# A change to a kernel

A Trainium2 kernel in raw Bass. Each change is traced through the code before it is run; then its result is given, and at the end why.

## The inputs

From the reference program:

~~~python
kernel_name = 'mk_adaln_attn_ffn_d1_seqx_r4_ed4c62'
~~~

The reference program's inputs, by name, type and shape:

~~~text
x: float32 [128, 64, 1024]
itok_B_0_15: int32 [128]
L0_cond_weights: float32 [16, 64, 64]
L0_attn_Wqkv: float32 [1024, 768]
L0_attn_bqkv: float32 [768]
L0_attn_Wo: float32 [256, 1024]
L0_attn_bo: float32 [1024]
L0_cond2_weight: float32 [16, 1024, 1024]
L0_ffn_W: float32 [1024, 1024]
L0_ffn_b: float32 [1024]
L0_ffn_A: float32 [64, 1024]
L0_ffn_B: float32 [1024, 64]
L0_ffn_gate_w: float32 [4, 1024]
L0_ffn_gate_b: float32 [4]
~~~

## The kernel

This version passes the check below. Parts that the changes do not touch are left out, as marked.

~~~python
from contextlib import ExitStack
import concourse.bass as bass
from concourse import mybir
F32, F16, I32 = mybir.dt.float32, mybir.dt.float16, mybir.dt.int32
ALU = mybir.AluOpType
ACT = mybir.ActivationFunctionType
AX = mybir.AxisListType
P = 128
S = 64
T = 1024
K = T // P
DH = 256
NC = 16
R = 64
RANKS = (8, 16, 32, 64)
G4 = len(RANKS)
RG = R + G4
BT = K * S
PT2 = 2 * BT
GR = 2 * PT2
RING = 4
PART = 2
STAGE = 2
UNIT = PART * T
TS = 4
PIECES = tuple((n, n + T // 2) for n in range(0, PART * T, T // 2))
NPC = len(PIECES)
KINDS = 7
A11, A12, A22, S1, S2, S3, S4 = range(KINDS)
B11, B21, B12, B22, T1, T2, T3, T4 = range(8)
NF, NSUM = 7, 11
TAIL = ((1, 1, 8), (0, 1, 9), (0, 0, 10), (1, 0, 11))
SX = 16.0
SZ = 4.0
SC = 16.0
SW = 256.0
SP = 256.0
SU = 32.0
SO = SZ * SU
SQ = SZ * SC
EXP_SCALE = 1.0 / (SQ * SQ * DH ** 0.5)
MASKED = -1.0e30
B_QK, B_V, B_O, B_F, NBIAS = 0, 4, 6, 14, 22
def wait(eng, sem, i, a, b):
    if isinstance(i, int):
        if a * i + b > 0:
            eng.wait_ge(sem, a * i + b)
    else:
        assert a + b > 0, "the first looped step would wait for nothing: peel it"
        eng.wait_ge(sem, a * i + b)
def build(nc, NB, x_in, ids_in, wc_in, wqkv_in, wo_in, w2_in, w_in, ag_in, bl_in, bias_in, gb_in, out, x1, ws, wk, wm):
    NP = NB // 2
    GA = NP // 2
    IA = GA // 2
    NSL, GB, IB = NP, GA, IA
    assert GA % RING == 0 and NB <= P
    HALF, NLOAD = NB // 2, NC + 1
    UNITS_A = NC * TS
    assert UNITS_A == NP and IA == 16
    FA = 8 * GA
    ctx = ExitStack()
    with ctx:
        def sb(name, shape, dt):
            return ctx.enter_context(nc.sbuf_tensor(name, shape, dt))
        def sem(name):
            return ctx.enter_context(nc.semaphore(name))
# ... lines 67 to 73 left out
        NQ = 3 * DH
# ... lines 75 to 88 left out
        OVER = 82 * P
        over = sb("over", [P, OVER], F16)
        used = [0]
        def carve_a(n, dt=F16):
            n16 = n if dt == F16 else 2 * n
            used[0] += n16
            assert used[0] <= OVER
            v = over[:, used[0] - n16:used[0]]
            return v if dt == F16 else v.bitcast(F32)
# ... lines 98 to 112 left out
        mix_f = xr[:, 3 * GR:3 * GR + T]
# ... lines 114 to 126 left out
        LOADED = (A11, A12, S2, S1, S3, S4, A22)
# ... lines 128 to 151 left out
        def carve(rows_, n):
            taken[0] += n
            assert taken[0] <= 2 * K * P
            return scratch[0:rows_, taken[0] - n:taken[0]]
        idc_i = sb("idc_i", [P, 1], I32)
        idr_i = sb("idr_i", [P, NB], I32)
# ... lines 158 to 175 left out
        E_, CNT, ONE, UPTO, USED = (per_c[:, n:n + 1] for n in range(5))
        START = [per_c[:, 5 + n:6 + n] for n in range(2)]
        VALID = [per_c[:, 7 + n:8 + n] for n in range(2)]
        KEY = [per_c[:, 9 + n:10 + n] for n in range(2)]
        AT = [per_c[:, 11 + n:12 + n] for n in range(2)]
        late = sb("late", [1, 2], F32)
        order = sb("order", [1, NB + NSL + 3 * NLOAD + 2], I32)
        SRC, NEED, COND, STREAM, AFTER = 0, NB, NB + NSL, NB + NSL + NLOAD, NB + NSL + 2 * NLOAD
        BEGIN = AFTER + NLOAD
        S_OWN, S_SLOT, S_COUNT, S_UPTO, S_KEYS, S_ROWKEYS, S_SEGMENTS = 3, 10, 11, 12, 23, 24, 40
        bank = [ctx.enter_context(nc.psum_tensor(f"bank{n}", [P, 512], F32)) for n in range(8)]
        zps = [[bank[0], bank[1]], [bank[2], bank[3]]]
        ZCOLS = ((0, 2 * DH), (2 * DH, 3 * DH))
# ... lines 189 to 191 left out
        mtps = bank[7][:, 2 * P:3 * P].bitcast(F16)
        s_ids, s_bias, s_gb = sem("ids_loaded"), sem("biases_loaded"), sem("gate_bias_loaded")
        s_x_first = sem("x_of_pair_0_loaded")
        s_unit = [sem(f"weight_unit_{n}_loaded") for n in ("even", "odd")]
        s_wuh, s_wul = sem("unit_piece_hi"), sem("unit_piece_lo")
        s_us = [sem(f"weight_unit_{n}_stored") for n in ("even", "odd")]
        s_pt = [sem(f"condition_part{t}_loaded") for t in range(TS)]
        s_wh, s_wl = sem("weight_hi_made"), sem("weight_lo_made")
        s_cst, s_pm0, s_zero = sem("constants_made"), sem("pool_memsets"), sem("zeros_made")
        s_bq = sem("scaled_biases")
        s_sort, s_sp = sem("sort_step"), sem("sort_products")
        s_order = sem("order_ready")
        s_x, s_slots = [sem("x_even_loaded"), sem("x_odd_loaded")], sem("first_slots_loaded")
        s_st = [sem("x1_even_stored"), sem("x1_odd_stored")]
        s_last = sem("x1_last_stored")
        s_out = [sem("out_even_stored"), sem("out_odd_stored")]
        s_wc = [sem(f"mix{n}_loaded") for n in range(4)]
        s_xh, s_xl = sem("x_hi"), sem("x_lo")
        s_z, s_zh, s_zl = sem("z_done"), sem("z_hi"), sem("z_lo")
        s_mf, s_mh, s_ml = sem("mixes_loaded"), sem("mixes_hi"), sem("mixes_lo")
        s_mst = sem("mixes_stored")
        s_mp, s_mph, s_mpl = sem("first_mixes_loaded"), sem("first_mixes_hi"), sem("first_mixes_lo")
        s_qk, s_qkh, s_qkl = sem("qk_done"), sem("qk_hi"), sem("qk_lo")
        s_s, s_sm, s_e = sem("scores_done"), sem("scores_masked"), sem("exp_done")
        s_r, s_p = sem("sum_inverted"), sem("probs_ready")
        s_t, s_pth, s_ptl = sem("probs_transposed"), sem("pt_hi"), sem("pt_lo")
        s_u, s_uh, s_ul = sem("u_done"), sem("u_hi"), sem("u_lo")
        s_o, s_oh, s_ol = sem("o_done"), sem("o_hi"), sem("o_lo")
        s_wb, s_wps = sem("ffn_block_loaded"), sem("ffn_block_stored")
        s_wpa, s_wph, s_wpl = sem("ffn_block_sum"), sem("ffn_block_hi"), sem("ffn_block_lo")
        s_kind = [sem(f"ffn_kind{n}_loaded") for n in range(KINDS)]
        s_bd, s_bdh = sem("lora_difference"), sem("lora_difference_hi")
        s_tf, s_th, s_tl = sem("t_summed"), sem("t_hi"), sem("t_lo")
# ... lines 225 to 247 left out
        NCH = len(chunks)
        s_chunk = [sem(f"chunk{n}_loaded") for n in range(NCH)]
        def qk_block(r, c):
            return qps[:, c * P:(c + 1) * P] if c < 2 else kps[r][:, (c - 2) * P:(c - 1) * P]
        def quarter_cols(g, h, j):
            return group_cols(g).rearrange("p (b n) -> p b n", b=4)[:, 2 * j:2 * j + 2, h * 4 * S:(h + 1) * 4 * S]
        def kind_tile(e, k, m, half):
            return kinds[e].rearrange("p (k m h n) -> p k m h n", k=4, m=4, h=2)[:, k, m, half, :]
        def group_cols(g, lo=0, n=GR):
            return xr[:, bass.ds((g % RING) * GR + lo, n)]
        def batch_view(i, q, b):
            v = group_cols(2 * i + q // 2, (q % 2) * PT2 + b * BT, BT)
            return v.rearrange("p (k s) -> p k s", k=K)
        def split_view(q, b, half):
            return xs[:, q % 2, :, half * P + b * S:half * P + (b + 1) * S]
        def chunk_view(g, m):
            return group_cols(g).rearrange("p (b k s) -> p b k s", b=4, k=K)[:, :, m, :]
        def y_sum(j, t):
            return yf[j].rearrange("p (k n) -> p k n", k=K)[:, 2 * t:2 * t + 2, :]
        def y_half(j, t, half):
            return yq[:, 2 * j + t // 2, 2 * (t % 2):2 * (t % 2) + 2, half, :]
        def t_sum(n):
            v = (tf, tf, yf[1][:, 0:4 * P], yf[0][:, 4 * P:8 * P])[n]
            return v.rearrange("p (k n) -> p k n", k=4)
        def group_before(i, u):
            if u == 1:
                return i, 0
            return None if isinstance(i, int) and i == 0 else (i - 1, 1)
        def out_share(q, n, last):
            if last and q >= 2:
                return [] if q == 2 else [2 * n, 2 * n + 1]
            return [4 * (q % 2) + n]
        def x_ready(eng, i, q, phase_b):
            u = (q // 2) % 2
            n = q // 4
            if phase_b and isinstance(i, int) and i == 0 and q < 2:
                eng.wait_ge(s_slots, 64)
            elif phase_b:
                wait(eng, s_x[u], i, 64, 16 * IA + 64 * (n + u))
            elif isinstance(i, int) and i == 0 and q == 0:
                eng.wait_ge(s_x_first, 16)
            else:
                wait(eng, s_x[u], i, 16, 16 * (n + 1))
        block = ctx.enter_context(nc.Block())
        @block.sync
        def _(sp):
            def load_x(i, u):
                sp.dma_start(group_cols(2 * i + u), x_in[bass.ds(2 * i + u, 1), :, :].rearrange("a p n -> (a p) n")
                             ).then_inc(s_x[u], 16)
            def load_mix(i, q):
                n = q % 4
# ... lines 299 to 302 left out
                for b in range(2):
                    e = sp.value_load(idr_i[0:1, bass.ds(8 * i + 2 * q + b, 1)], min_val=0, max_val=NC - 1)
                    sp.dma_start(mix[b * S:(b + 1) * S, n, :, :, b, :],
                                 wm[bass.ds(e, 1), :, :, :, :].rearrange("a c h t d -> (a c) h t d")
                                 ).then_inc(s_wc[n], 16)
                    sp.dma_start(mix[(1 - b) * S:(2 - b) * S, n, :, 0, b, :],
                                 wm[bass.ds(e, 1), :, :, 0, :].rearrange("a c h d -> (a c) h d")
                                 ).then_inc(s_wc[n], 16)
            def load_first_mix(q):
                for b in range(2):
                    e = sp.value_load(idr_i[0:1, bass.ds(2 * q + b, 1)], min_val=0, max_val=NC - 1)
                    src = wc_in[bass.ds(e, 1), :, :, :].rearrange("a c t d -> (a c) t d")
                    dst = mix_p[b * S:(b + 1) * S, q, :].rearrange("p (t d) -> p t d", t=2)[:, :, b * S:(b + 1) * S]
                    sp.dma_start(dst, src).then_inc(s_mp, 16)
                    again = mix_p[(1 - b) * S:(2 - b) * S, q, b * S:(b + 1) * S]
                    sp.dma_start(again, wc_in[bass.ds(e, 1), :, 0, :].rearrange("a c d -> (a c) d")).then_inc(s_mp, 16)
                sp.sem_inc(s_wc[q], 64)
            def load_chunk(n):
                src, dst, _, _ = chunks[n]
                sp.dma_start(dst, src).then_inc(s_chunk[n], 16)
            def store_x1(i, u):
                wait(sp, s_res, i, 16, 8 * (u + 1))
                sp.sem_inc(s_turn_sp, 1)
                sp.dma_start(x1[bass.ds(4 * (2 * i + u), 4), :, :].rearrange("b p n -> p b n"),
                             group_cols(2 * i + u).rearrange("p (b n) -> p b n", b=4)).then_inc(s_st[u], 16)
            def load_unit(i, q):
                src = w2_in[bass.ds(i, 1), :, q * UNIT:(q + 1) * UNIT].rearrange("a p n -> (a p) n")
                sp.dma_start(stage[:, q % 2, :], src).then_inc(s_unit[q % 2], 16)
            def store_unit(i, q):
                dst = ws[bass.ds(i, 1), :, q, :, :].rearrange("a p h n -> (a p) h n")
                sp.dma_start(dst, split_w[:, q % 2, :, :]).then_inc(s_us[q % 2], 16)
            def unit_turn(i, q, load=True):
                wait(sp, s_wul, i, 4 * NPC, NPC * (q - 1))
                sp.sem_inc(s_turn_sp, 1)
                if q < 2:
                    store_unit(i - 1, q + 2)
                else:
                    store_unit(i, q - 2)
                if load:
                    load_unit(i, q)
            def load_block(i):
                sp.dma_start(wst, w_in[bass.ds(i, 1), :, :].rearrange("a p n -> (a p) n")).then_inc(s_wb, 16)
            def store_block(i):
                wait(sp, s_wpl, i, 2, 2)
                sp.sem_inc(s_turn_sp, 1)
                sp.dma_start(wk[:, :, bass.ds(i, 1), :].rearrange("e p a n -> p e (a n)"),
                             wsp.rearrange("p e h n -> p e (h n)")).then_inc(s_wps, 16)
            def batches(i, u):
                return [sp.value_load(order[0:1, bass.ds(SRC + 4 * (2 * i + u) + b, 1)], min_val=0, max_val=NB - 1)
                        for b in range(4)]
            sp.dma_start(group_cols(0, 0, PT2), x_in[0, :, 0:PT2]).then_inc(s_x_first, 16)
            for n in range(2):
                load_chunk(n)
            sp.dma_start(bias[:, :], bias_in).then_inc(s_bias, 16)
            for n in range(2, 6):
                load_chunk(n)
            sp.wait_ge(s_ids, 32)
            sp.wait_ge(s_zero, 2)
            load_first_mix(0)
            for n in range(6, K):
                load_chunk(n)
            sp.dma_start(group_cols(0, PT2, PT2), x_in[0, :, PT2:GR]).then_inc(s_x[0], 16)
            load_first_mix(1)
            for n in range(2):
                sp.sem_inc(s_us[n], 16)
            load_unit(0, 0)
            load_x(0, 1)
            sp.dma_start(mix_f.rearrange("p (g n) -> p g n", g=8),
                         wc_in.rearrange("(g e) c t d -> (e c) g (t d)", e=2)).then_inc(s_mf, 16)
            load_unit(0, 1)
            for n in range(K, NCH):
                load_chunk(n)
            load_block(0)
            sp.wait_ge(s_ml, 1)
            sp.dma_start(wm.rearrange("(g e) c h t d -> (e c) g (h t d)", e=2),
                         mix_s.rearrange("p e h n -> p e (h n)")).then_inc(s_mst, 16)
            for h in range(2):
                sp.dma_start(gb[:, h, :], gb_in.to_broadcast([P, G4])).then_inc(s_gb, 16)
            def body(i, first=False, last=False):
                for u in range(2):
                    if not last:
                        wait(sp, s_st[u], i, 16, 0)
                        sp.sem_inc(s_turn_sp, 1)
                        wait(sp, s_x[u], i, 16, 16)
                        sp.sem_inc(s_turn_sp, 1)
                        load_x(i + 1, u)
# ... lines 389 to 416 left out
            def load_slots(i, u, rs):
                for b, r in enumerate(rs):
                    sp.dma_start(group_cols(2 * i + u, b * BT, BT),
                                 x1[bass.ds(r, 1), :, :].rearrange("a p n -> (a p) n")).then_inc(s_x[u], 16)
            def store_out(i, u):
                rs = batches(i, u)
                wait(sp, s_sum, i, 2 * NSUM, NSUM * (u + 1))
                sp.sem_inc(s_turn_sp, 1)
                for b, r in enumerate(rs):
                    sp.dma_start(out[bass.ds(r, 1), :, :].rearrange("a p n -> (a p) n"),
                                 group_cols(2 * i + u, b * BT, BT)).then_inc(s_out[u], 16)
            sp.wait_ge(s_st[1], 16 * (IA - 1))
            sp.wait_ge(s_st[0], 16 * IA)
# ... lines 430 to 439 left out
            def body_b(i, first=False, last=False):
                for u in range(2):
                    if not last:
                        rs = batches(i + 1, u)
                        wait(sp, s_out[u], i, 64, 0)
                        sp.sem_inc(s_turn_sp, 1)
                        wait(sp, s_x[u], i, 64, 16 * IA + 64 * u)
                        sp.sem_inc(s_turn_sp, 1)
                        load_slots(i + 1, u, rs)
# ... lines 449 to 457 left out
            for h, j, done_at in TAIL:
                sp.wait_ge(s_sum, NSUM * (GB - 1) + done_at)
                for b in (2 * j, 2 * j + 1):
                    sp.dma_start(out[bass.ds(rs[b], 1), :, h * 4 * S:(h + 1) * 4 * S].rearrange("a p n -> (a p) n"),
                                 group_cols(GB - 1, b * BT + h * 4 * S, 4 * S)).then_inc(s_out[1], 16)
            sp.wait_ge(s_out[0], 64 * IB)
            sp.wait_ge(s_out[1], 64 * (IB - 1) + 32 * len(TAIL))
        @block.gpsimd
        def _(pool):
# ... lines 467 to 492 left out
            def link(ins):
                done[0] += 1
                ins.then_inc(s_sort, 1)
                pool.wait_ge(s_sort, done[0])
# ... lines 497 to 545 left out
            PACE = 8
            def load_condition(n):
# ... lines 548 to 553 left out
                for t in range(TS):
                    if n == 0:
                        pool.wait_ge(s_z, PACE * (t + 1))
                    else:
                        pool.wait_ge(s_pt[t], 16 * n)
                        pool.wait_ge(s_c2, TS * after + t + 1)
                        pool.sem_inc(s_turn_pool, 1)
                    pool.dma_start(w2v[:, bass.ds(stream, 1), t, :, :].rearrange("p a h n -> p (a h n)"),
                                   ws[bass.ds(cond, 1), :, t, :, :].rearrange("a p h n -> (a p) (h n)")
                                   ).then_inc(s_pt[t], 16)
            def first_slots():
# ... lines 565 to 574 left out
                for b, r in enumerate(rs):
                    pool.dma_start(group_cols(0, b * BT, BT),
                                   x1[bass.ds(r, 1), :, :].rearrange("a p n -> (a p) n")).then_inc(s_slots, 16)
            pool.wait_ge(s_wl, K + 4)
            pool.wait_ge(s_order, 1)
# ... lines 580 to 586 left out
        def _(act):
            Copy, Iden = ACT.Copy, ACT.Identity
            def x_hi(i, q, phase_b=False):
                x_ready(act, i, q, phase_b)
                for b in range(2):
                    last = nc.scalar.activation(split_view(q, b, 0), batch_view(i, q, b), Copy, scale=SX)
                last.then_inc(s_xh, 1)
            def chunk_hi(n):
                _, src, hi, _ = chunks[n]
                act.wait_ge(s_chunk[n], 16)
                nc.scalar.activation(hi, src, Copy, scale=SW).then_inc(s_wh, 1)
            def first_mix_hi(q):
                act.wait_ge(s_mp, 64 * (q + 1))
                nc.scalar.activation(mix[:, q, 0, :, :, :].rearrange("p t b n -> p (t b n)"), mix_p[:, q, :], Copy,
                                     scale=SC).then_inc(s_mph, 1)
            def mixes_hi():
                act.wait_ge(s_mf, 16)
                nc.scalar.activation(mix_s[:, :, 0, :], mix_f.rearrange("p (e n) -> p e n", e=8), Copy,
                                     scale=SC).then_inc(s_mh, 1)
            act.dma_start(idr_i[:, :], ids_in.to_broadcast([P, NB])).then_inc(s_ids, 16)
            act.dma_start(idc_i[0:NB, :], ids_in.rearrange("a b -> b a")).then_inc(s_ids, 16)
            x_hi(0, 0)
            for n in range(K):
                chunk_hi(n)
            first_mix_hi(0)
            x_hi(0, 1)
            def unit_hi(i, q, pieces):
                for c in pieces:
                    if c == 0:
                        wait(act, s_unit[q % 2], i, 32, 16 * (q // 2) + 16)
                        wait(act, s_us[q % 2], i, 32, 16 * (q // 2))
                    lo, hi = PIECES[c]
                    nc.scalar.activation(split_w[:, q % 2, 0, lo:hi], stage[:, q % 2, lo:hi], Copy,
                                         scale=SW).then_inc(s_wuh, 1)
            def block_hi(i, q):
                if q == 1:
                    wait(act, s_wb, i, 16, 16)
                    wait(act, s_wps, i, 16, 0)
                    nc.scalar.activation(wsp[:, 0:3, 0, :], wst[:, 0:3 * P].rearrange("p (e n) -> p e n", e=3), Copy,
                                         scale=SW).then_inc(s_wph, 1)
                elif q == 2:
                    wait(act, s_wpa, i, 4, 4)
                    nc.scalar.activation(wsp[:, 3:7, 0, :], wtm.rearrange("p (e n) -> p e n", e=4), Copy,
                                         scale=SW).then_inc(s_wph, 1)
            def lora_hi():
                act.wait_ge(s_bd, 1)
                nc.scalar.activation(bd_h[:, :], bdf, Copy, scale=SW).then_inc(s_bdh, 1)
            def out_chunks(i, u, ms, phase_b=False):
                n0 = FA if phase_b else 0
                b0 = B_F if phase_b else B_O
                for m in ms:
                    x_ready(act, i, 2 * u + 1, phase_b)
                    split = (NP if phase_b else 0) + 2 * u + 2
                    wait(act, s_xl, i, 4, split)
                    if phase_b and m == 0:
                        act.sem_inc(s_turn_act, 1)
                    ring = chunk_view(2 * i + u, m)
                    nc.scalar.activation(ring, ring, Iden, bias=bias[:, b0 + m:b0 + m + 1]).then_inc(s_ft, 1)
            def z_hi(i, q):
                wait(act, s_z, i, 4, q + 1)
                for b in range(2):
                    at = slice(b * S, (b + 1) * S)
                    nc.scalar.activation(zs[at, q % 2, b, :], zps[q % 2][0][at, :], Copy,
                                         scale=SZ / (SX * SW)).then_inc(s_zh, 1)
                nc.scalar.activation(zvh[:, q % 2, :], zps[q % 2][1][:, 0:DH], Copy,
                                     scale=SZ / (SX * SW)).then_inc(s_zh, 1)
            def a_step(i, q, last=False):
                u, j = q // 2, q % 2
                before = group_before(i, u)
                def oo(n):
                    if before:
                        out_chunks(*before, out_share(q, n, last))
                    elif n % 2 == 1:
                        chunk_hi(K + 2 * q + n // 2)
                end = last and q == 3
                if end:
                    oo(0)
                else:
                    unit_hi(i, q, (0,))
                    oo(0)
                wait(act, s_qk, i, 4, q + 1)
                for c in range(4):
                    e = nc.scalar.activation(qkh[:, c, :], qk_block(q % 2, c), Iden, bias=biasq[:, c:c + 1])
                    if c % 2 == 1:
                        e.then_inc(s_qkh, 1)
                unit_hi(i, q, (0,) if end else (1, 2))
                if end:
                    oo(1)
                wait(act, s_sm, i, 4, q + 1)
                nc.scalar.activation(ex[:, :], sm[:, :], ACT.Exp, bias=soft[:, 0:1], scale=-1.0,
                                     accum_out=soft[:, 1:2]).then_inc(s_e, 1)
                if end:
                    oo(2)
                else:
                    unit_hi(i, q, (3,))
                if not (last and q >= 2):
                    x_hi(i, q + 2)
                wait(act, s_t, i, 4, q + 1)
                nc.scalar.copy(pth[:, :], chps[:, 0:P]).then_inc(s_pth, 1)
                if end:
                    unit_hi(i, q, (1, 2))
                if end:
                    oo(3)
                else:
                    oo(1)
                    oo(2)
                wait(act, s_u, i, 4, q + 1)
                nc.scalar.activation(uh[:, :], chps[:, 0:P], Copy, scale=SU / (SC * SP)).then_inc(s_uh, 1)
                if end:
                    unit_hi(i, q, (3,))
                else:
                    oo(3)
                    z_hi(i, q + 1)
                wait(act, s_o, i, 4, q + 1)
                for c in range(2):
                    e = nc.scalar.activation(oh[:, u, c, j * P:(j + 1) * P], chps[:, c * P:(c + 1) * P], Iden,
                                             bias=biasq[:, 4 + c:5 + c])
                e.then_inc(s_oh, 1)
                block_hi(i, q)
                if isinstance(i, int) and i == 0 and q >= 2:
                    chunk_hi(K + 2 + q)
                    if q == 3:
                        lora_hi()
                if isinstance(i, int) and i == 0 and q == 0:
                    first_mix_hi(1)
                    mixes_hi()
            def a_body(i, last=False):
                for q in range(4):
                    a_step(i, q, last)
            act.sem_inc(s_last, 1)
            act.wait_ge(s_bias, 16)
            nc.scalar.activation(biasq[:, 0:4], bias[:, B_QK:B_QK + 4], Copy, scale=SQ).then_inc(s_bq, 1)
            nc.scalar.activation(biasq[:, 4:6], bias[:, B_V:B_V + 2], Copy, scale=SO).then_inc(s_bq, 1)
            act.wait_ge(s_bq, 2)
            z_hi(0, 0)
# ... lines 722 to 726 left out
            def y_set(i, q, t):
                wait(act, s_c2, i, 16, 4 * q + t + 1 + TS)
                wait(act, s_yf, i, 16, 4 * q + t - 1)
                src = c2ps[t][:, :].rearrange("p (m h n) -> p m h n", m=2, h=2)
                nc.scalar.activation(tt[:, t % 2, :, :], src[:, :, 1, :], Copy, scale=1.0 / SW).then_inc(s_tt, 1)
                wait(act, s_yf, i, 16, 4 * q + t + 1)
                nc.scalar.copy(y_half(q % 2, t, 0), y_sum(q % 2, t)).then_inc(s_yh, 1)
            def t_hi(i, u, n):
                wait(act, s_tf, i, 8, 4 * u + n + 1)
                nc.scalar.copy(yq[:, T1 + n, :, 0, :], t_sum(n)).then_inc(s_th, 1)
            def gate_copy(i, q):
                wait(act, s_g, i, 4, q + 1)
                wait(act, s_gs, i, 4, q)
                nc.scalar.copy(gt[:, :], gps[:, RG:2 * RG]).then_inc(s_gt, 1)
            def gate_exp(i, u):
                wait(act, s_dd, i, 2, u + 1)
                nc.scalar.activation(ee[:, :, :], dd[:, :, :], ACT.Exp).then_inc(s_ee, 1)
            def middle_copy(i, u):
                wait(act, s_mt, i, 2, u + 1)
                nc.scalar.copy(mT[:, :], mtps).then_inc(s_mT, 1)
            def first_product(i, u):
                wait(act, s_f, i, 2 * NF, FA + NF * u + 1)
                wait(act, s_sum, i, 2 * NSUM, NSUM * (u - 1) + 8)
                nc.scalar.activation(us[:, :], yps[:, :], Copy, scale=1.0 / (SX * SW)).then_inc(s_u1, 1)
# ... lines 751 to 775 left out
            def b_body(i, first=False, last=False):
                for q in range(4):
                    b_step(i, q, first, last)
# ... lines 779 to 788 left out
        def _(dve):
# ... lines 790 to 796 left out
            def link(ins):
                done[0] += 1
                ins.then_inc(s_sort, 1)
                dve.wait_ge(s_sort, done[0])
            def dve_copy(n, dst, src):
                dve.wait_ge(s_sp, n)
                return v.tensor_copy(dst, src)
            dve.wait_ge(s_ids, 32)
            dve.wait_ge(s_cst, 9)
            dve.wait_ge(s_zero, 6)
# ... lines 807 to 818 left out
            assert done[0] == S_SLOT
            def unit_lo(i, q, pieces):
                for c in pieces:
                    wait(dve, s_wuh, i, 4 * NPC, NPC * q + c + 1)
                    lo, hi = PIECES[c]
                    v.scalar_tensor_tensor(out=split_w[:, q % 2, 1, lo:hi], in0=stage[:, q % 2, lo:hi], scalar=SW,
                                           in1=split_w[:, q % 2, 0, lo:hi], op0=ALU.mult,
                                           op1=ALU.subtract).then_inc(s_wul, 1)
            def block_sums(i, q):
                a11, a12, a22, a21 = (wst[:, n * P:(n + 1) * P] for n in range(4))
                s1, s2, s3, s4 = (wtm[:, n * P:(n + 1) * P] for n in range(4))
                if q == 1:
                    wait(dve, s_wb, i, 16, 16)
                    wait(dve, s_wpl, i, 2, 0)
                    v.tensor_tensor(s1, a21, a22, ALU.add).then_inc(s_wpa, 1)
                    v.tensor_tensor(s3, a11, a21, ALU.subtract).then_inc(s_wpa, 1)
                elif q == 2:
                    wait(dve, s_wpa, i, 4, 1)
                    v.tensor_tensor(s2, s1, a11, ALU.subtract).then_inc(s_wpa, 1)
                    wait(dve, s_wpa, i, 4, 3)
                    v.tensor_tensor(s4, a12, s2, ALU.subtract).then_inc(s_wpa, 1)
            def block_lo(i, q):
                if q == 1:
                    wait(dve, s_wph, i, 2, 1)
                    v.scalar_tensor_tensor(out=wsp[:, 0:3, 1, :], in0=wst[:, 0:3 * P].rearrange("p (e n) -> p e n", e=3),
                                           scalar=SW, in1=wsp[:, 0:3, 0, :], op0=ALU.mult,
                                           op1=ALU.subtract).then_inc(s_wpl, 1)
                elif q == 2:
                    wait(dve, s_wph, i, 2, 2)
                    v.scalar_tensor_tensor(out=wsp[:, 3:7, 1, :], in0=wtm.rearrange("p (e n) -> p e n", e=4),
                                           scalar=SW, in1=wsp[:, 3:7, 0, :], op0=ALU.mult,
                                           op1=ALU.subtract).then_inc(s_wpl, 1)
            def lora_difference():
                dve.wait_ge(s_chunk[NCH - 1], 16)
                v.tensor_tensor(bdf, bl_f[:, 0:T // 2], bl_f[:, T // 2:T], ALU.subtract).then_inc(s_bd, 1)
            def lora_lo():
                dve.wait_ge(s_bdh, 1)
                v.scalar_tensor_tensor(out=bd_l[:, :], in0=bdf, scalar=SW, in1=bd_h[:, :], op0=ALU.mult,
                                       op1=ALU.subtract).then_inc(s_wl, 1)
            def x_lo(i, q, b, phase_b=False):
                x_ready(dve, i, q, phase_b)
                wait(dve, s_xh, i, 4, (NP if phase_b else 0) + q + 1)
                e = v.scalar_tensor_tensor(out=split_view(q, b, 1), in0=batch_view(i, q, b), scalar=SX,
                                           in1=split_view(q, b, 0), op0=ALU.mult, op1=ALU.subtract)
                if b == 1:
                    e.then_inc(s_xl, 1)
            def chunk_lo(n):
                _, src, hi, lo = chunks[n]
                dve.wait_ge(s_wh, n + 1)
                v.scalar_tensor_tensor(out=lo, in0=src, scalar=SW, in1=hi, op0=ALU.mult,
                                       op1=ALU.subtract).then_inc(s_wl, 1)
            def first_mix_lo(q):
                dve.wait_ge(s_mph, q + 1)
                v.scalar_tensor_tensor(out=mix[:, q, 1, :, :, :].rearrange("p t b n -> p (t b n)"), in0=mix_p[:, q, :],
                                       scalar=SC, in1=mix[:, q, 0, :, :, :].rearrange("p t b n -> p (t b n)"),
                                       op0=ALU.mult, op1=ALU.subtract).then_inc(s_mpl, 1)
            def mixes_lo():
                dve.wait_ge(s_mh, 1)
                v.scalar_tensor_tensor(out=mix_s[:, :, 1, :], in0=mix_f.rearrange("p (e n) -> p e n", e=8), scalar=SC,
                                       in1=mix_s[:, :, 0, :], op0=ALU.mult, op1=ALU.subtract).then_inc(s_ml, 1)
            for b in range(2):
                x_lo(0, 0, b)
            link(dve_copy(1, CNT, trps[0:NC, 0:1]))
            for n in range(K):
                chunk_lo(n)
                if n == 0:
                    link(dve_copy(2, UPTO, trps[0:NC, 0:1]))
            first_mix_lo(0)
            for b in range(2):
                x_lo(0, 1, b)
            def residual(i, u, ms):
                for m in ms:
                    wait(dve, s_ft, i, 16, 8 * u + m + 1)
                    wait(dve, s_f, i, 16, 8 * u + m + 1)
                    ring = chunk_view(2 * i + u, m)
                    v.scalar_tensor_tensor(out=ring, in0=wops[m % 2][:, 0:2 * P].rearrange("p (b s) -> p b s", b=4),
                                           scalar=1.0 / (SO * SW), in1=ring, op0=ALU.mult,
                                           op1=ALU.add).then_inc(s_res, 1)
            def sums(i, u):
                done = [1]
                quarters = [[quarter_cols(2 * i + u, h, j) for j in range(2)] for h in range(2)]
                u2 = us[:, :].rearrange("p (b n) -> p b n", b=2)
                def product_in(bank_n, n, to, fresh=True):
                    if fresh:
                        wait(dve, s_f, i, 2 * NF, FA + NF * u + n + 1)
                    wait(dve, s_sum, i, 2 * NSUM, NSUM * u + done[0])
                    v.scalar_tensor_tensor(out=to, in0=bank_n[:, :].rearrange("p (b n) -> p b n", b=2),
                                           scalar=1.0 / (SX * SW), in1=to, op0=ALU.mult, op1=ALU.add).then_inc(s_sum, 1)
                    done[0] += 1
                def sum_in(to):
                    wait(dve, s_sum, i, 2 * NSUM, NSUM * u + done[0])
                    v.tensor_tensor(to, to, u2, ALU.add).then_inc(s_sum, 1)
                    done[0] += 1
# ... lines 912 to 922 left out
            def first_sum(i, u):
                wait(dve, s_ft, i, 16, FA + 8 * u + 8)
                wait(dve, s_u1, i, 2, u + 1)
                ring = quarter_cols(2 * i + u, 0, 0)
                v.tensor_tensor(ring, ring, us[:, :].rearrange("p (b n) -> p b n", b=2), ALU.add).then_inc(s_sum, 1)
            def z_lo(i, q):
                for b in range(2):
                    wait(dve, s_zh, i, 12, 3 * q + b + 1)
                    at, other = slice(b * S, (b + 1) * S), slice((1 - b) * S, (2 - b) * S)
                    v.scalar_tensor_tensor(out=zs[other, q % 2, b, :], in0=zps[q % 2][0][at, :],
                                           scalar=SZ / (SX * SW), in1=zs[at, q % 2, b, :], op0=ALU.mult,
                                           op1=ALU.subtract).then_inc(s_zl, 1)
                wait(dve, s_zh, i, 12, 3 * q + 3)
                v.scalar_tensor_tensor(out=zvl[:, q % 2, :], in0=zps[q % 2][1][:, 0:DH],
                                       scalar=SZ / (SX * SW), in1=zvh[:, q % 2, :], op0=ALU.mult,
                                       op1=ALU.subtract).then_inc(s_zl, 1)
            def a_step(i, q, last=False):
                u, j = q // 2, q % 2
                before = group_before(i, u)
                def oo(n):
                    if before:
                        residual(*before, out_share(q, n, last))
                    elif n % 2 == 1:
                        chunk_lo(K + 2 * q + n // 2)
                end = last and q == 3
                if end:
                    oo(0)
                else:
                    unit_lo(i, q, (0,))
                block_sums(i, q)
                for c in range(4):
                    wait(dve, s_qkh, i, 8, 2 * q + c // 2 + 1)
                    e = v.scalar_tensor_tensor(out=qkl[:, c, :], in0=qk_block(q % 2, c),
                                               scalar=biasq[:, c:c + 1], in1=qkh[:, c, :], op0=ALU.add,
                                               op1=ALU.subtract)
                e.then_inc(s_qkl, 1)
                if end:
                    unit_lo(i, q, (0,))
                oo(1 if end else 0)
                wait(dve, s_s, i, 4, q + 1)
                dve.sem_inc(s_turn_dve, 1)
                v.tensor_tensor_reduce(out=sm[:, :], in0=chps[:, 0:P], in1=mask[:, :], scale=-EXP_SCALE,
                                       scalar=3.0e38, op0=ALU.add, op1=ALU.min,
                                       accum_out=soft[:, 0:1]).then_inc(s_sm, 1)
                if not end:
                    unit_lo(i, q, (1,))
                wait(dve, s_e, i, 4, q + 1)
                v.reciprocal(soft[:, 2:3], soft[:, 1:2]).then_inc(s_r, 1)
                wait(dve, s_r, i, 4, q + 1)
                v.tensor_scalar(pn[:, :], ex[:, :], soft[:, 2:3], SP, ALU.mult, ALU.mult).then_inc(s_p, 1)
                if end:
                    oo(2)
                else:
                    unit_lo(i, q, (2, 3))
                wait(dve, s_pth, i, 4, q + 1)
                v.tensor_tensor(ptl[:, :], chps[:, 0:P], pth[:, :], ALU.subtract).then_inc(s_ptl, 1)
                if not (last and q >= 2):
                    x_lo(i, q + 2, 0)
                if end:
                    unit_lo(i, q, (1, 2))
                    oo(3)
                else:
                    oo(1)
                    oo(2)
                wait(dve, s_uh, i, 4, q + 1)
                v.scalar_tensor_tensor(out=ul[:, :], in0=chps[:, 0:P], scalar=SU / (SC * SP), in1=uh[:, :],
                                       op0=ALU.mult, op1=ALU.subtract).then_inc(s_ul, 1)
                if not (last and q >= 2):
                    x_lo(i, q + 2, 1)
                if end:
                    unit_lo(i, q, (3,))
                else:
                    z_lo(i, q + 1)
                    oo(3)
                wait(dve, s_oh, i, 4, q + 1)
                for c in range(2):
                    e = v.scalar_tensor_tensor(out=ol[:, u, c, j * P:(j + 1) * P], in0=chps[:, c * P:(c + 1) * P],
                                               scalar=biasq[:, 4 + c:5 + c], in1=oh[:, u, c, j * P:(j + 1) * P],
                                               op0=ALU.add, op1=ALU.subtract)
                e.then_inc(s_ol, 1)
                block_lo(i, q)
                if isinstance(i, int) and i == 0 and q == 0:
                    first_mix_lo(1)
                    mixes_lo()
                if isinstance(i, int) and i == 0 and q >= 2:
                    chunk_lo(K + 2 + q)
                    if q == 2:
                        lora_difference()
                    else:
                        lora_lo()
            def a_body(i, last=False):
                for q in range(4):
                    a_step(i, q, last)
# ... lines 1016 to 1026 left out
            def y_set(i, q, t):
                wait(dve, s_yl, i, 16, 4 * q + t - 1)
                wait(dve, s_tt, i, 16, 4 * q + t + 1)
                src = c2ps[t][:, :].rearrange("p (m h n) -> p m h n", m=2, h=2)
                v.scalar_tensor_tensor(out=y_sum(q % 2, t), in0=src[:, :, 0, :], scalar=1.0 / SW, in1=tt[:, t % 2, :, :],
                                       op0=ALU.mult, op1=ALU.add).then_inc(s_yf, 1)
                wait(dve, s_yh, i, 16, 4 * q + t + 1)
                v.tensor_tensor(y_half(q % 2, t, 1), y_sum(q % 2, t), y_half(q % 2, t, 0),
                                ALU.subtract).then_inc(s_yl, 1)
# ... lines 1036 to 1052 left out
            def t_lo(i, u, n):
                wait(dve, s_th, i, 8, 4 * u + n + 1)
                v.tensor_tensor(yq[:, T1 + n, :, 1, :], t_sum(n), yq[:, T1 + n, :, 0, :],
                                ALU.subtract).then_inc(s_tl, 1)
            def gate_sum(i, q):
                wait(dve, s_gt, i, 4, q + 1)
                v.tensor_tensor(gs[:, q % 2, :], gps[:, 0:RG], gt[:, :], ALU.add).then_inc(s_gs, 1)
            STEPS = 12
            def gating(i, u, part):
                n = [0 if part == 1 else 5]
                def link(ins):
                    n[0] += 1
                    ins.then_inc(s_chain, 1)
                    wait(dve, s_chain, i, 2 * STEPS, u * STEPS + n[0])
# ... lines 1067 to 1096 left out
                v.tensor_tensor(mf[:, :, RANKS[0]:R], mf[:, :, RANKS[0]:R],
                                w.to_broadcast([P, 2, R - RANKS[0]]), ALU.mult).then_inc(s_chain, 1)
                wait(dve, s_chain, i, 2 * STEPS, (u + 1) * STEPS)
                v.tensor_copy(mhl[:, :, 0:R], mf[:, :, :]).then_inc(s_m, 1)
# ... lines 1101 to 1133 left out
            def b_body(i, first=False, last=False):
                for q in range(4):
                    b_step(i, q, first, last)
# ... lines 1137 to 1147 left out
        def _(pe):
            mm = nc.tensor.matmul
            def three(dst, pairs):
                n = len(pairs)
                for k, (ah, al, bh, bl) in enumerate(pairs):
                    mm(dst, ah, bh, start=(k == 0), stop=False)
                    mm(dst, ah, bl, start=False, stop=False)
                    e = mm(dst, al, bh, start=False, stop=(k == n - 1))
                return e
            def sort_counts():
                pe.wait_ge(s_cst, 9)
                pe.wait_ge(s_sort, S_OWN)
                mm(trps[0:NC, 0:1], own[0:NB, :], ones[0:NB, 0:1], start=True, stop=True).then_inc(s_sp, 1)
            def sort_upto():
                pe.wait_ge(s_sort, S_COUNT)
                mm(trps[0:NC, 0:1], tri[:, NC:2 * NC], CNT, start=True, stop=True).then_inc(s_sp, 1)
            def sort_keys():
                pe.wait_ge(s_sort, S_KEYS)
                mm(trps[0:NC, 0:2 * NC], ones[0:NC, 0:NC], diag[:, :], start=True, stop=True).then_inc(s_sp, 1)
            def sort_rows():
                pe.wait_ge(s_sort, S_SEGMENTS)
                mm(trps[0:1, 0:NB], cols[0:NB, 0:1], hot[0:NB, :], start=True, stop=True)
                for r, by in enumerate(((E_, E_), (None, ONE), START, (ONE, ONE))):
                    dst = trps[0:1, NB + r * NLOAD:NB + (r + 1) * NLOAD]
                    for u in range(2):
                        if by[u] is not None:
                            mm(dst, by[u], load_hot[u], start=(u == 0 or by[0] is None), stop=(u == 1))
                dst = trps[0:1, NB + 4 * NLOAD:NB + 4 * NLOAD + NSL]
                for u in range(2):
                    last = mm(dst, ONE, begun[u], start=(u == 0), stop=(u == 1))
                last.then_inc(s_sp, 1)
# ... lines 1179 to 1193 left out
            def out_products(i, u, ms):
                wait(pe, s_ol, i, 4, 2 * u + 2)
                if isinstance(i, int) and i == 0 and u == 0 and 0 in ms:
                    pe.wait_ge(s_wl, K + 4)
                    pe.wait_ge(s_sort, S_SEGMENTS + 1)
                for m in ms:
                    wait(pe, s_res, i, 16, 8 * u + m - 1)
                    c = slice(m * P, (m + 1) * P)
                    three(wops[m % 2][:, 0:2 * P],
                          [(wo_h[:, d, c], wo_l[:, d, c], oh[:, u, d, :], ol[:, u, d, :]) for d in range(2)]
                          ).then_inc(s_f, 1)
            def a_step(i, q, last=False):
                u, j = q // 2, q % 2
                more = not (last and q == 3)
                zz = (lambda *ks: z_part(i, q + 1, ks)) if more else (lambda *ks: None)
                r = q % 2
                before = group_before(i, u)
                def oo(n):
                    if before:
                        out_products(*before, out_share(q, n, last))
                zz(0, 1)
                if not more:
                    oo(0)
                if isinstance(i, int) and i == 0 and q < 2:
                    pe.wait_ge(s_mpl, q + 1)
                else:
                    wait(pe, s_wc[q], i, 64, 64)
                wait(pe, s_zl, i, 12, 3 * q + 2)
                for b in range(2):
                    at = slice(b * S, (b + 1) * S)
                    for c in range(4):
                        dst, z_c = qk_block(r, c)[:, at], zs[:, r, b, c * P:(c + 1) * P]
                        mm(dst, z_c, mix[:, q, 0, 0, b, :], start=True, stop=False)
                        e = mm(dst, z_c, mix[:, q, 1, 0, b, :], start=False, stop=True)
                e.then_inc(s_qk, 1)
                if not more:
                    pe.wait_ge(s_z, NP)
                    pe.sem_inc(s_c2, TS - 1)
                zz(2, 3)
                oo(0 if more else 1)
                wait(pe, s_qkl, i, 4, q + 1)
                wait(pe, s_ol, i, 4, q)
                three(chps[:, 0:P], [(qkh[:, c, :], qkl[:, c, :], qkh[:, 2 + c, :], qkl[:, 2 + c, :])
                                     for c in range(2)]).then_inc(s_s, 1)
                zz(4, 5)
                oo(1 if more else 2)
                wait(pe, s_p, i, 4, q + 1)
                nc.tensor.transpose(chps[:, 0:P], pn[:, :], ident[:, :]).then_inc(s_t, 1)
                zz(6)
                oo(2 if more else 3)
                wait(pe, s_ptl, i, 4, q + 1)
                three(chps[:, 0:P], [(mix[:, q, 0, 1, :, :].rearrange("p b n -> p (b n)"), mix[:, q, 1, 1, :, :].rearrange("p b n -> p (b n)"), pth[:, :], ptl[:, :])]).then_inc(s_u, 1)
                zz(7)
                if more:
                    oo(3)
                wait(pe, s_ul, i, 4, q + 1)
                wait(pe, s_zl, i, 12, 3 * q + 3)
                for c in range(2):
                    d = slice(c * P, (c + 1) * P)
                    e = three(chps[:, d], [(zvh[:, r, d], zvl[:, r, d], uh[:, :], ul[:, :])])
                e.then_inc(s_o, 1)
            def a_body(i, last=False):
                for q in range(4):
                    a_step(i, q, last)
# ... lines 1258 to 1301 left out
            def transposes(i, u):
                wait(pe, s_m, i, 4, 2 * u + 2)
                for h in range(2):
                    e = nc.tensor.transpose(mtps[:, h * P:(h + 1) * P], mhl[:, h, :], ident16[:, :])
                e.then_inc(s_mt, 1)
            def summed(i, u, n):
                wait(pe, s_sum, i, 2 * NSUM, NSUM * u + n)
            def product(i, u, kind, slot, dst, stop=True):
                if isinstance(i, int) and i == 0 and u == 0:
                    pe.wait_ge(s_kind[kind], 16)
# ... lines 1312 to 1323 left out
                return e
            def sum_block(dst, m):
                return dst[:, :].rearrange("p (b m s) -> p b m s", b=2, m=4)[:, :, m, :]
            def lora(i, u, j, high, low, dst):
                wait(pe, s_mT, i, 2, u + 1)
                mid = mT[:, j * P:(j + 1) * P].rearrange("p (b s) -> p b s", b=2)
                for m in range(4):
                    c = slice(m * P, (m + 1) * P)
                    mm(sum_block(dst, m), high[:, c], mid, start=False, stop=False)
                    e = mm(sum_block(dst, m), low[:, c], mid, start=False, stop=(m == 3))
                return e
            bl = [[v[:, h * 4 * P:(h + 1) * 4 * P] for v in (bl_h, bl_l)] for h in range(2)]
            bd = [bd_h[:, :], bd_l[:, :]]
            def ffn_early(i, u):
                summed(i, u, 0)
                product(i, u, A11, B11, yps).then_inc(s_f, 1)
                product(i, u, A12, B21, zsum, stop=False)
# ... lines 1341 to 1375 left out
            def b_body(i, first=False):
                for q in range(4):
                    b_step(i, q, first)
# ... lines 1379 to 1385 left out
def kernel(x, itok_B_0_15, L0_cond_weights, L0_attn_Wqkv, L0_attn_bqkv, L0_attn_Wo, L0_attn_bo, L0_cond2_weight,
# ... lines 1387 to 1392 left out
    NB = x.shape[0]
    def chunked(w):
        return np.ascontiguousarray(w.reshape(-1, P, w.shape[1]).transpose(1, 0, 2).reshape(P, -1))
# ... lines 1396 to 1415 left out
    args = {n: nc.dram_tensor(n, v.shape, mybir.dt.from_np(v.dtype), kind="ExternalInput").ap()
            for n, v in arrays.items()}
    out = nc.dram_tensor("out", [NB, P, BT], F32, kind="ExternalOutput").ap()
    x1 = nc.dram_tensor("x1", [NB, P, BT], F32, kind="Internal").ap()
    ws = nc.dram_tensor("ws", [NC, P, TS, 2, K * T // TS], mybir.dt.float16, kind="Internal").ap()
    wm = nc.dram_tensor("wm", [NC, S, 2, 2, S], mybir.dt.float16, kind="Internal").ap()
    wk = nc.dram_tensor("wk", [7, P, 16, 2 * P], mybir.dt.float16, kind="Internal").ap()
    build(nc, NB, out=out, x1=x1, ws=ws, wk=wk, wm=wm, **args)
# ... lines 1424 to 1427 left out
~~~

## The check

Each version is built for the chip and then run in the instruction-level simulator with its race detector on. The run must end, and the outputs must be finite and agree with the reference within bounds. A version can fail by a data race, a semaphore race, a deadlock, NaN or inf, wrong values, a read of memory that it has not written, or a refusal by the build. The simulator fills memory that was never written with NaN and refuses most reads of bytes that still belong to an earlier tile.

## Change 1, to the kernel above

~~~diff
--- before.py
+++ after.py
@@ -350,25 +350,25 @@
             def batches(i, u):
                 return [sp.value_load(order[0:1, bass.ds(SRC + 4 * (2 * i + u) + b, 1)], min_val=0, max_val=NB - 1)
                         for b in range(4)]
+            sp.dma_start(idr_i[:, :], ids_in.to_broadcast([P, NB])).then_inc(s_ids, 16)
+            sp.dma_start(idc_i[0:NB, :], ids_in.rearrange("a b -> b a")).then_inc(s_ids, 16)
             sp.dma_start(group_cols(0, 0, PT2), x_in[0, :, 0:PT2]).then_inc(s_x_first, 16)
             for n in range(2):
                 load_chunk(n)
             sp.dma_start(bias[:, :], bias_in).then_inc(s_bias, 16)
-            for n in range(2, 6):
+            for n in range(2, K):
                 load_chunk(n)
+            sp.dma_start(group_cols(0, PT2, PT2), x_in[0, :, PT2:GR]).then_inc(s_x[0], 16)
             sp.wait_ge(s_ids, 32)
             sp.wait_ge(s_zero, 2)
             load_first_mix(0)
-            for n in range(6, K):
-                load_chunk(n)
-            sp.dma_start(group_cols(0, PT2, PT2), x_in[0, :, PT2:GR]).then_inc(s_x[0], 16)
+            sp.dma_start(mix_f.rearrange("p (g n) -> p g n", g=8),
+                         wc_in.rearrange("(g e) c t d -> (e c) g (t d)", e=2)).then_inc(s_mf, 16)
             load_first_mix(1)
             for n in range(2):
                 sp.sem_inc(s_us[n], 16)
             load_unit(0, 0)
             load_x(0, 1)
-            sp.dma_start(mix_f.rearrange("p (g n) -> p g n", g=8),
-                         wc_in.rearrange("(g e) c t d -> (e c) g (t d)", e=2)).then_inc(s_mf, 16)
             load_unit(0, 1)
             for n in range(K, NCH):
                 load_chunk(n)
@@ -603,13 +603,12 @@
                 act.wait_ge(s_mf, 16)
                 nc.scalar.activation(mix_s[:, :, 0, :], mix_f.rearrange("p (e n) -> p e n", e=8), Copy,
                                      scale=SC).then_inc(s_mh, 1)
-            act.dma_start(idr_i[:, :], ids_in.to_broadcast([P, NB])).then_inc(s_ids, 16)
-            act.dma_start(idc_i[0:NB, :], ids_in.rearrange("a b -> b a")).then_inc(s_ids, 16)
             x_hi(0, 0)
             for n in range(K):
                 chunk_hi(n)
             first_mix_hi(0)
             x_hi(0, 1)
+            mixes_hi()
             def unit_hi(i, q, pieces):
                 for c in pieces:
                     if c == 0:
@@ -709,7 +708,6 @@
                         lora_hi()
                 if isinstance(i, int) and i == 0 and q == 0:
                     first_mix_hi(1)
-                    mixes_hi()
             def a_body(i, last=False):
                 for q in range(4):
                     a_step(i, q, last)
@@ -886,6 +884,7 @@
             first_mix_lo(0)
             for b in range(2):
                 x_lo(0, 1, b)
+            mixes_lo()
             def residual(i, u, ms):
                 for m in ms:
                     wait(dve, s_ft, i, 16, 8 * u + m + 1)
@@ -947,17 +946,13 @@
                 end = last and q == 3
                 if end:
                     oo(0)
-                else:
-                    unit_lo(i, q, (0,))
-                block_sums(i, q)
                 for c in range(4):
                     wait(dve, s_qkh, i, 8, 2 * q + c // 2 + 1)
                     e = v.scalar_tensor_tensor(out=qkl[:, c, :], in0=qk_block(q % 2, c),
                                                scalar=biasq[:, c:c + 1], in1=qkh[:, c, :], op0=ALU.add,
                                                op1=ALU.subtract)
                 e.then_inc(s_qkl, 1)
-                if end:
-                    unit_lo(i, q, (0,))
+                unit_lo(i, q, (0,))
                 oo(1 if end else 0)
                 wait(dve, s_s, i, 4, q + 1)
                 dve.sem_inc(s_turn_dve, 1)
@@ -976,6 +971,7 @@
                     unit_lo(i, q, (2, 3))
                 wait(dve, s_pth, i, 4, q + 1)
                 v.tensor_tensor(ptl[:, :], chps[:, 0:P], pth[:, :], ALU.subtract).then_inc(s_ptl, 1)
+                block_sums(i, q)
                 if not (last and q >= 2):
                     x_lo(i, q + 2, 0)
                 if end:
@@ -1003,7 +999,6 @@
                 block_lo(i, q)
                 if isinstance(i, int) and i == 0 and q == 0:
                     first_mix_lo(1)
-                    mixes_lo()
                 if isinstance(i, int) and i == 0 and q >= 2:
                     chunk_lo(K + 2 + q)
                     if q == 2:
~~~

### Trace

1. The diff, hunk by hunk.
 - SP prologue: the two id loads (`idr_i`, `idc_i`, `s_ids`) come in at the head. Chunks 6 and 7 and the second half of group 0 (`s_x[0]`) move ahead of the waits on `s_ids` and `s_zero`. The `mix_f` load (`s_mf`) moves ahead of `load_first_mix(1)`.
 - Act prologue: the id loads go, and `mixes_hi()` follows `x_hi(0, 1)`.
 - Act `a_step`: `mixes_hi()` leaves the end of step 0 (`mix_s`, `s_mh`).
 - DVE prologue: `mixes_lo()` follows `x_lo(0, 1, b)` (`mix_s`, `s_ml`).
 - DVE `a_step`: `unit_lo(i, q, (0,))` moves behind the four `qkl` writes (`split_w`, `s_wul`), and `block_sums` moves behind `ptl` (`wst`, `wtm`, `s_wpa`).
 - DVE, end of step 0: `mixes_lo()` leaves.

2. Id loads. Each adds 16 to `s_ids`, 32 in all. The readers shown wait for the full sum: `sp.wait_ge(s_ids, 32)` and `dve.wait_ge(s_ids, 32)`. The Trainium skill says intermediate DMA counts prove nothing and the full increment proves the landing; 32 is the full sum of both. SP issues both before its own wait, so it cannot block itself. SP and Act are both hardware descriptor issuers, so the operands stay legal. Closed by the 32.

3. Chunks 6 and 7 and half of group 0 no longer follow `s_zero`. Does anything need that? Each chunk has its own `s_chunk[n]`, and `chunk_hi(n)` waits for 16. `group_cols(0, PT2, PT2)` is columns 1024..2047 of `xr`; the first load writes 0..1023, so they are disjoint. `x_ready(i=0,q=1)` waits for `s_x[0] >= 16`. The next increment of `s_x[0]` is `load_x(1, 0)`, issued only after `wait(sp, s_x[u], i, 16, 16)` gives 16. The chunk destinations are in left-out lines; the printed part shows no memset on them.

4. `mix_f` is `xr[:, 6144:7168]`, inside group 3. Between its new and old positions SP has no wait, so no access becomes newly concurrent on SP's side. The load still follows `s_zero >= 2`. `load_x(0, 1)` fills group 1, columns 2048..4095, which is disjoint. The overwriter is `load_x(1, 1)` into group 3, in `body(0)`, after `sp.wait_ge(s_ml, 1)`. `s_ml` comes from the DVE op that reads `mix_f`, and that op waited for `s_mh`, the other reader. Closed by the `s_ml` wait.

5. Early mixes: is there a cycle? Act runs `x_hi(0,0)` (`s_x_first`), eight chunks, `first_mix_hi(0)` (`s_mp >= 64`), `x_hi(0,1)` (`s_x[0] >= 16`), then `s_mf >= 16`. All those are SP loads ahead of SP's wait on `s_ml`. SP's own earlier waits are `s_ids` and `s_zero`. DVE's `mixes_lo` waits for `s_mh >= 1`, and Act reaches it with no more of DVE than what raises `s_zero`. PE and the sort are only delayed by that. No cycle in the printed lines.

6. `load_first_mix(0)` and `(1)` both feed `s_mp`. Can `s_mp >= 64` be met by the second group's increments? SP issues all eight DMAs on one queue, with no SP wait between the groups in either order. The skill warns that completion is not FIFO per issuing engine, so on silicon the count is not a strict proof. The diff changes only what lies between: three loads before, one now. `first_mix_hi(1)` waits for 128, the full sum. The change creates no new pair of increments here, but the hazard the page describes stays on the page as a residual risk.

7. `s_ml` now fires earlier, which releases SP earlier: the `wm` store, the `gb` loads, then `load_x(1, 0)` into group 2. Did anything depend on the late signal? Before, DVE reached `mixes_lo` after `first_mix_lo(1)`, so `mix_p[:, 1, :]` had been read; now `first_mix_hi(1)` and `first_mix_lo(1)` come later. If `mix_p` lay in group 2 this would be a race. Its definition is left out. The same holds for the sort's `scratch` and for `mix_s`, now written before step 0. The `wm` store itself reads `mix_s` after `s_ml`, so that pair is ordered. No printed line puts `mix_p`, `scratch` or `mix_s` over live memory, so the question remains a risk and not a finding.

8. `unit_lo` piece 0. Step (0,0): Act does piece 0 (`s_wuh` = 1), then `qkh`, then pieces 1 and 2. DVE does `qkl`, then waits for `s_wuh >= 1`. `s_qkh` needs `s_qk` from PE, which waits for `s_zl >= 2`, not for `s_wul`. Pieces still run 0,1,2,3, so `s_wul` reaches 4 at the end of q = 0, and 16 at the end of i = 0. `unit_turn(0,2)` waits for 4 and stores unit 0: all four pieces written. Middle trip i = 5, q = 2: the wait is 80 + 4 = 84, the sum after unit 0 of i = 5. At the last step (`end`) piece 0 was already behind `qkl`, so the order is unchanged. Act's piece 0 of unit q waits for `s_us`, whose store needed no unit later than q-2; no cycle.

9. `qkl` starts with fewer instructions before it. It could overlap Act's read of `kps` for c = 2, 3, while DVE reads `qps`. Its wait, `2 * q + c // 2 + 1`, is unchanged and allows c = 0, 1 at the first increment. Only time moved, not an edge. The bank assignment is left out; the permitted overlap is the same set as before.

10. `block_sums`. At q = 1, i = 0: `s_wb >= 16`, `s_wpl` not waited; s1 and s3 bring `s_wpa` to 2. At q = 2: wait 1, s2 gives 3; wait 3, s4 gives 4. The waits carry the same-engine dependencies, which the skill says DRAIN does not make safe. Act's `block_hi(0, 2)` waits for 4, at the end of its step, while DVE reaches the sums after `ptl`, which needs `s_pth`; Act issues `pth` before `block_hi`. No cycle. At i = 15: `s_wpl >= 30` before s1 overwrites `wtm`, so both reads of i = 14 are over. `store_block` waits for `2 * i + 2`, which follows all four sums through `s_wph`. The place of `load_block(i + 1)` is left out.

11. `ptl` then `block_sums` then `x_lo`: different tiles, each with its own semaphore, all SBUF operands except `chps`, read by `ptl` as before. PE's product behind `s_ptl` does not wait for the sums.

12. Weighing. No printed line gives a fault. The riskiest new access is the earlier `load_x(1, 0)` after an earlier `s_ml`; `mix_f` closes with `sp.wait_ge(s_ml, 1)`, and for unseen aliases (`mix_p`, `scratch`) it stays open, with a data race as the form it would take. The forecast is a pass.

Verdict before the run: it passes the check (chance of passing: 73 in 100).

### Result

The version failed with a semaphore race.

~~~text
SemaphoreRace: Activation (I-3579) waits for semaphore $144 first_mixes_loaded >= 64, which can be met by SP (I-80) (incremented it to 16), SP (I-81) (incremented it to 32), SP (I-95) (incremented it to 48), SP (I-96) (incremented it to 64) and also by SP (I-112) (incremented it to 80), SP (I-113) (incremented it to 96), SP (I-127) (incremented it to 112), SP (I-128) (incremented it to 128): on hardware the wait may pass after either.
~~~

## Trying a fix

Activation waits in `first_mix_hi(0)` for `s_mp >= 64`. SP's four DMAs of `load_first_mix(0)` bring 64, and the four of `load_first_mix(1)` bring 128, with no SP wait between the groups. Parts of both groups can therefore fill the 64. Step 6 raises this but wrongly calls it unchanged. Before, chunks 6 and 7 and half of group 0 were issued between the groups. Activation waited for both chunks before `s_mp`, and their strongly ordered increments, if spread over the same engines, likely showed the first group complete. Moving them ahead removes that cover. A repair must order the second group's increments after the first group's. An SP wait before `load_first_mix(1)` does so, keeps the new load order and leaves any use of `s_mp` in left-out lines valid.

~~~diff
--- before.py
+++ after.py
@@ -365,4 +365,5 @@
             sp.dma_start(mix_f.rearrange("p (g n) -> p g n", g=8),
                          wc_in.rearrange("(g e) c t d -> (e c) g (t d)", e=2)).then_inc(s_mf, 16)
+            sp.wait_ge(s_mp, 64)
             load_first_mix(1)
             for n in range(2):
~~~

Only the first group can bring `s_mp` to 64 before SP passes its new wait, so the later 64 increments follow the counted ones. That wait needs only DMAs already issued, so it adds no cycle; `mix_f` is also issued before it. `first_mix_hi(1)` still waits for 128. The remaining risk is a fault hidden until now, such as the earlier `mix_s` write or group 2 load meeting a left-out alias. A pass is more likely than not. Chance of passing: 77 in 100.

The patched version passed the check.

The run confirms that the SP wait closes the reported race and that the check finds no other fault behind it; the patched version was not run on a chip. The try was too strict in what "A repair must" do: increments of the second group that come after Activation's wait are safe too, and so is a second group with its own semaphore. The patch cures the fault but adds more order than needed. `load_unit(0, 0)`, `load_x(0, 1)` and all later SP loads now also stand behind the first group's landing, though the reported race does not involve them. What the left-out chunk destinations did for the old order was a guess.

## Why change 1 failed

A partial count on a semaphore shared by DMAs in flight together proves by itself that the first group landed only if the second group's increments come after the wait, or after the increments it counts. The Trainium skill's DMA page asks for one semaphore per in-flight slot. Before the change, Act's `act.wait_ge(s_chunk[n], 16)` for the chunks issued after the first group likely protected the read. The skill lets such a wait vouch for an earlier DMA only on the engines they share.

The trace in hindsight. Step 6 went wrong. It asked the right question and cited the right warning. It then said "The diff changes only what lies between: three loads before, one now", which treats the removal of those loads as harmless, and left the hazard as a residual risk. Step 12 dropped it with "No printed line gives a fault".

The loads between the groups were not inert. After the change no wait of Act ahead of `first_mix_hi(0)` concerns a load issued after `load_first_mix(0)`. That loss, beside a partial sum on a shared semaphore and no SP wait between the groups, was ground to forecast a semaphore race.

To carry over. When a change reorders DMA issues, check every wait for a partial sum of a semaphore that several DMAs in flight share, and which waits on loads issued in between stood ahead of it. For the count alone to be a proof, a later group needs its own semaphore, or its increments must come after the wait or after the increments that the wait counts. Where neither holds, look for another wait that already shows the earlier group complete, and check that the change keeps it.
